# A change to a kernel

A Trainium2 kernel in raw Bass. Each change is traced through the code before it is run; then its result is given, and at the end why.

## The inputs

From the reference program:

~~~python
kernel_name = 'mk_gnn_resnorm_d1_gnn_r64_4a1ac7'
_drawn_inputs = setup_inputs
def setup_inputs(seed: int=0):
    np.random.seed(seed)
    _w = jnp.asarray
    def _rec_inputs():
        import jax
        import jax.numpy as jnp
        _gk = jax.random.key(seed)
        x = -0.0006008 + 1.001 * jax.random.normal(jax.random.fold_in(_gk, 1), (100000, 256), jnp.float32)
        src = jax.random.randint(jax.random.fold_in(_gk, 2), (25000,), 0, 100000, jnp.int32)
        dst = jnp.minimum((100000 * jax.random.uniform(jax.random.fold_in(_gk, 3), (25000,)) ** 2.0).astype(jnp.int32), 99999)
        _o = jnp.argsort(dst, stable=True)
        src = src[_o]
        dst = dst[_o]
        return (x, src, dst)
    x, src, dst = _rec_inputs()
    def _L0_gnn_setup():
        import jax, jax.numpy as jnp
        import numpy as np
        N, E, D = (10000, 5000, 256)
        key = jax.random.key(seed)
        k1, k2, k3, k4 = jax.random.split(key, 4)
        x = jax.random.normal(k1, (N, D), dtype=jnp.float32)
        edge_index = jax.random.randint(k2, (2, E), 0, N, dtype=jnp.int64)
        s = 1.0 / np.sqrt(D)
        w1 = jax.random.uniform(k3, (D, D), dtype=jnp.float32, minval=-s, maxval=s)
        b1 = jnp.zeros((D,), dtype=jnp.float32)
        w2 = jax.random.uniform(k4, (D, D), dtype=jnp.float32, minval=-s, maxval=s)
        b2 = jnp.zeros((D,), dtype=jnp.float32)
        return {'x': x, 'edge_index': edge_index, 'w1': w1, 'b1': b1, 'w2': w2, 'b2': b2}
    _L0_gnn_all = _L0_gnn_setup()
    _L0_gnn_in = {k: v for k, v in _L0_gnn_all.items() if k in ('w1', 'b1', 'w2', 'b2')}
    del _L0_gnn_all
    return {'x': x, 'src': src, 'dst': dst, 'L0_gnn_w1': _L0_gnn_in['w1'], 'L0_gnn_b1': _L0_gnn_in['b1'], 'L0_gnn_w2': _L0_gnn_in['w2'], 'L0_gnn_b2': _L0_gnn_in['b2']}
def setup_inputs(seed=0):
    import zlib
    import numpy as np
    out = dict(_drawn_inputs(seed))
    spreads = {'L0_gnn_b1': (0.0, 0.1), 'L0_gnn_b2': (0.0, 0.1)}
    factors = {}
    for name, (base, spread) in spreads.items():
        noise = np.random.default_rng([zlib.crc32(name.encode()), seed]).standard_normal(out[name].shape)
        drawn = base * np.exp(spread * noise) if base else spread * noise
        out[name] = jnp.asarray(drawn.astype(out[name].dtype))
    for name, factor in factors.items():
        out[name] = (out[name] * factor).astype(out[name].dtype)
    return out
~~~

## The kernel

This version passes the check below. Parts that the changes do not touch are left out, as marked.

~~~python
from contextlib import ExitStack
import concourse.bass as bass
from concourse import mybir
P = 128
ALU = mybir.AluOpType
ACT = mybir.ActivationFunctionType
F32 = mybir.dt.float32
F32R = mybir.dt.float32r
BF16 = mybir.dt.bfloat16
F16 = mybir.dt.float16
I32 = mybir.dt.int32
U = 6
class Step:
    def __init__(self, turn, k):
        self.turn, self.k = turn, k
    def plus(self, n):
        return Step(self.turn, self.k + n)
    def slot(self, slots):
        return self.k % slots
    def within(self, groups):
        return not isinstance(self.turn, int) or 0 <= self.k < groups
    def has(self, n):
        if isinstance(self.turn, int):
            return self.k >= n
        assert U + self.k >= n, "not so in the loop's first turn"
        return True
    def loops(self):
        return not isinstance(self.turn, int)
    def last(self, groups):
        return isinstance(self.turn, int) and self.k == groups - 1
    def times(self, per, more=0):
        return self.turn * (U * per) + (self.k * per + more)
    def visits(self, slots, per):
        return self.turn * (U // slots * per) + (self.k // slots + 1) * per
def steps(engine, body, groups, ahead, behind):
    turns = (groups - ahead) // U
    for n in range(-ahead, U):
        body(Step(0, n))
    with engine.Fori(1, turns) as turn:
        for k in range(U):
            body(Step(turn, k))
    for n in range(turns * U, groups + behind):
        body(Step(0, n))
def gnn_kernel(nc, x, src, dst, w1, b1, w2, b2, out):
    N, D = x.shape
    E, = src.shape
    KD = D // P
    J = 4
    ROWS = J * P
    EG = -(-E // ROWS)
    EP = EG * ROWS
    ET = EG * J
    NG = -(-N // ROWS)
    TAIL = (N - (NG - 1) * ROWS) // J
    NC = NG * J
    QE = 2 * P
    Q = EP // QE
    SHIFT_P, SHIFT_G = 2, 9
    DIGIT = 8
# ... lines 60 to 70 stand in the diff
        def sem(name):
# ... lines 72 to 81 stand in the diff
        b1c = sb("b1c", [P, KD])
        b2row = sb("b2row", [P, D])
        b2parts = sb("b2parts", [P, D], F32R)
        ones = sb("ones", [P, P], F32R)
        onesf = sb("onesf", [P, P])
        below = sb("below", [P, P])
        ident = sb("ident", [P, P])
        b2zero = sb("b2zero", [P, D])
        b2high = sb("b2high", [P, D], F32R)
        onesc = onesf[:, 0:1]
        eps = sb("eps", [P, 1])
# ... lines 93 to 120 stand in the diff
        group_sum = sb("group_sum", [P, NG])
        dst_now = sb("dst_now", [P, NX, J], I32)
        row_now = sb("row_now", [P, 3, J], I32)
        onesg = sb("onesg", [P, NG])
        onese = sb("onese", [P, ET])
        group_scan = sb("group_scan", [P, NG])
        base = sb("base", [P, NG])
        rowf = sb("rowf", [P, NG, J])
        row_idx = sb("row_idx", [P, NC], I32)
        xs = sb("xs", [P, NX, J, D])
# ... lines 131 to 137 left out
        onep, onec = sb("onep", [P, NO, J, P], BF16), sb("onec", [P, NO, J, NC], BF16)
        ys = sb("ys", [P, NY, J, D])
# ... lines 140 to 142 left out
        def over(ring, shape, dt, at=0):
            size = 1
            for n in shape:
                size *= n
            flat = ring[:].rearrange("p " + "abc"[:len(ring.shape) - 1].replace("", " ").strip() + " -> p ("
                                     + "abc"[:len(ring.shape) - 1].replace("", " ").strip() + ")").bitcast(dt)
            names = "abcd"[:len(shape)].replace("", " ").strip()
# ... lines 150 to 157 stand in the diff
        hid_ps = ps("hid_ps", [P, KD, ROWS])
        out_ps = ps("out_ps", [P, J, D])
# ... lines 160 to 198 stand in the diff
        n_agg = [sem(f"n_agg{n}") for n in range(NA)]
        n_xa, n_turned, n_high, n_xt = sem("n_xa"), sem("n_turned"), sem("n_high"), sem("n_xt")
        n_layer1, n_relu, n_hh, n_hl, n_layer2 = (
            sem("n_layer1"), sem("n_relu"), sem("n_hh"), sem("n_hl"), sem("n_layer2"))
        n_y, n_nmean, n_sq, n_std, n_rstd, n_out = (
            sem("n_y"), sem("n_nmean"), sem("n_sq"), sem("n_std"), sem("n_rstd"), sem("n_out"))
        n_stored = [sem(f"n_stored{n}") for n in range(NY)]
# ... lines 206 to 208 left out
        out_groups = out[0:(NG - 1) * ROWS, :].rearrange("(g p j) d -> g p j d", p=P, j=J)
        x_tail = x[N - full:N, :].rearrange("(p j) d -> p j d", j=J)
# ... lines 211 to 216 stand in the diff
        def group(view, step):
            i = step.times(1)
            return view[i] if isinstance(i, int) else view[bass.ds(i, 1)].rearrange("a p j d -> p (a j) d")
# ... lines 220 to 240 stand in the diff
            def edges(i):
                if i.has(0) and i.within(EG):
                    if i.has(NM):
                        sp.wait_ge(e_scan, i.times(KD, KD * (1 - NM)))
# ... lines 245 to 247 left out
                    sp.dma_start(same[:, n, :], row.broadcast_to([P, ROWS])).then_inc(e_same[n], 16)
                m = i.plus(-NM)
                if m.has(0) and m.within(EG):
                    sp.wait_ge(e_agg, m.times(1, 1))
                    sp.dma_start(group(agg_groups, m), ys[:, m.slot(NY), :, :]).then_inc(e_stored[m.slot(NY)], 16)
            steps(sp, edges, EG, 1, NM)
            def nodes(i):
                if i.has(0) and i.within(NG):
                    n = i.slot(NX)
                    if i.has(NX):
                        sp.wait_ge(n_y, i.times(1, 1 - NX))
                    elif i.k == 0:
                        sp.wait_ge(e_turned, EG)
                    if i.last(NG):
                        sp.dma_start(xs[0:TAIL, n, :, :], x_tail).then_inc(n_x[n], 16)
                    else:
                        sp.dma_start(xs[:, n, :, :], group(x_groups, i)).then_inc(n_x[n], 16)
                m = i.plus(-NX)
                if m.has(0) and m.within(NG):
                    sp.wait_ge(n_out, m.times(1, 1))
                    if m.last(NG):
                        sp.dma_start(out_tail, ys[0:TAIL, m.slot(NY), :, :]).then_inc(n_stored[m.slot(NY)], 16)
                    else:
                        sp.dma_start(group(out_groups, m), ys[:, m.slot(NY), :, :]).then_inc(n_stored[m.slot(NY)], 16)
            steps(sp, nodes, NG, 1, NX)
            for n in range(NY):
# ... lines 274 to 282 stand in the diff
            pool.memset(onese[:], 1.0)
            pool.memset(ident[:], 0.0)
            pool.memset(carry_col[:], 0.0)
            pool.memset(carry_scan[:], 0.0)
            pool.memset(b2zero[:], 0.0)
            pool.iota(iota_i[:], pattern=[[1, max(NC, HOT)]], base=0, channel_multiplier=0)
# ... lines 289 to 296 stand in the diff
            pool.affine_select(out=below[:], in_=onesf[:], compare_op=ALU.is_gt, fill=0.0, base=0,
                               pattern=[[1, P]], channel_multiplier=-1)
            pool.tensor_copy(iota_c[:], iota_i[:, 0:NC])
            pool.tensor_copy(iota_p[:], iota_i[:, 0:P])
            pool.tensor_copy(edge_q[:], edge_qi[:]).then_inc(s_iota, 1)
# ... lines 302 to 307 stand in the diff
                    n = i.slot(NX)
# ... lines 309 to 315 stand in the diff
                        pool.indirect_dma_start(
                            xs[:, n, j, :], None, x,
                            bass.IndirectOffsetOnAxis(ap=dst_now[:, n, j:j + 1], axis=0)).then_inc(e_x[n], 16)
            steps(pool, edges, EG, 1, 0)
            pool.wait_ge(t_rows, 1)
            for n in range(NY):
                pool.wait_ge(e_stored[n], 16 * len(range(n, EG, NY)))
            def nodes(i):
                if i.has(0) and i.within(NG):
                    n = i.slot(NA)
                    if i.has(NA):
                        pool.wait_ge(n_xa, i.times(1, 1 - NA))
# ... lines 328 to 330 left out
                    pool.sem_inc(n_issue, 1)
                    for j in range(J):
                        pool.indirect_dma_start(
                            aggs[:, n, j, :], None, agg_rows,
                            bass.IndirectOffsetOnAxis(ap=row_now[:, n, j:j + 1], axis=0),
                            bounds_check=EP - 1, oob_is_err=False).then_inc(n_agg[n], 16)
# ... lines 337 to 342 left out
        def layer1(m, n):
            parts = [(w, v, k) for k in range(KD) for w, v in ((w1h, xth), (w1l, xth), (w1h, xtl))]
# ... lines 345 to 348 left out
        def layer2(n, with_b2):
            parts = [(v, w, k) for k in range(KD) for v, w in ((hh, w2h), (hh, w2l), (hl, w2h))]
            for j in range(J):
                if with_b2:
                    nc.tensor.matmul(out_ps[:, j, :], ones[:], b2parts[:], start=True, stop=False)
                for at, (v, w, k) in enumerate(parts):
                    last = nc.tensor.matmul(out_ps[:, j, :], v[:, n, k, j * P:(j + 1) * P], w[:, k, :],
                                            start=(at == 0 and not with_b2), stop=(at == len(parts) - 1))
            return last
# ... lines 358 to 368 stand in the diff
                        pe.wait_ge(a_hot[d], i.times(1, 1))
                        for j in range(J):
# ... lines 371 to 377 left out
                pe.matmul(hid_ps[:, 1, 0:chunks], onesf[:], digit_total[:, 0:chunks], start=True, stop=True).then_inc(a_prefix[d], 1)
                pe.wait_ge(a_starts[d], 1)
                def place_edges(i):
                    m = i.plus(1)
                    if m.within(EG):
                        pe.wait_ge(b_hot[d], m.times(1, 1))
                        if m.has(1):
                            pe.wait_ge(b_copied[d], m.times(1))
# ... lines 386 to 389 left out
                        last.then_inc(b_turned[d], 1)
                    if i.has(0) and i.within(EG):
                        n = i.slot(2)
                        pe.wait_ge(b_copied[d], i.times(1, 1))
                        if i.has(1):
                            pe.wait_ge(b_masked[d], i.times(1))
                        for j in range(J):
                            for c in range(chunks):
# ... lines 398 to 441 stand in the diff
                    pe.wait_ge(e_x[j.slot(NX)], j.visits(NX, 16 * J))
                    if j.has(1):
                        pe.wait_ge(e_xt, j.times(1))
                    transposes(xs, j.slot(NX)).then_inc(e_turned, 1)
                if i.has(0) and i.within(EG):
                    pe.wait_ge(e_xt, i.times(1, 1))
                    for m in range(KD):
# ... lines 449 to 462 stand in the diff
                    if m.has(1):
# ... lines 464 to 472 stand in the diff
                    pe.wait_ge(n_xa, j.times(1, 1))
                    if j.has(1):
# ... lines 475 to 490 left out
        def _(act):
# ... lines 492 to 554 left out
        def _(dve):
            chain = [0]
            def then(ins):
                chain[0] += 1
# ... lines 559 to 567 stand in the diff
            dve.tensor_copy(w2h[:], w2f[:])
            dve.tensor_copy(b2parts[:], b2zero[:])
            then(dve.tensor_copy(b2high[:], b2row[:]))
            dve.tensor_copy(b2parts[0:1, :], b2row[0:1, :])
# ... lines 572 to 592 stand in the diff
                    return last
                def count_digits(i):
                    if i.has(0) and i.within(EG):
# ... lines 596 to 602 stand in the diff
                    counts = cnt_ps[:, c // 2, c % 2 * ET:(c % 2 + 1) * ET]
                    last = dve.tensor_tensor_scan(digit_scan[:, c, :], onese[:], counts, 0.0, ALU.mult, ALU.add)
                then(last)
                dve.tensor_copy(digit_total[:, 0:chunks], digit_scan[:, 0:chunks, ET - 1]).then_inc(a_total[d], 1)
# ... lines 607 to 612 left out
                for c in range(1, chunks):
                    for before in range(c):
                        then(dve.tensor_tensor(digit_base[:, c:c + 1], digit_base[:, c:c + 1],
                                               hid_ps[:, 1, before:before + 1], ALU.add))
# ... lines 617 to 623 stand in the diff
                def place_edges(i):
                    m = i.plus(1)
                    if m.within(EG):
                        if m.has(2):
                            dve.wait_ge(b_turned[d], m.times(1, -1))
                        one_hot(m, m.slot(2)).then_inc(b_hot[d], 1)
                    if i.has(0) and i.within(EG):
                        dve.wait_ge(b_equal[d], i.times(1, 1))
                        if i.has(2):
                            dve.wait_ge(b_place[d], i.times(1, -1))
# ... lines 634 to 679 stand in the diff
            dve.wait_ge(s_row_turned, 1)
            then(dve.tensor_copy(carry_row[0:1, :], out_ps[0:1, 0, 0:P]))
# ... lines 682 to 686 left out
            dve.scalar_tensor_tensor(run_q[0:Q, :], run_q[0:Q, :], 1.0, edge_q[0:Q, :], ALU.add,
# ... lines 688 to 700 stand in the diff
                    dve.wait_ge(e_layer2, m.times(1, 1))
                    if m.has(NY):
                        dve.wait_ge(e_stored[m.slot(NY)], m.plus(-NY).visits(NY, 16))
# ... lines 704 to 709 left out
                if m.has(0) and m.within(EG):
                    s = m.slot(2)
                    dve.wait_ge(e_same[m.slot(NM)], m.visits(NM, 16))
                    if m.has(2):
                        dve.wait_ge(e_hh, m.times(1, -1))
                    for h in range(KD):
# ... lines 716 to 720 left out
                        dve.tensor_tensor_scan(hsum[:, s, h, :], same[:, m.slot(NM), :], hid[:, s, h, :], before,
# ... lines 722 to 734 stand in the diff
                if m.has(0) and m.within(EG):
                    dve.wait_ge(e_hh, m.times(1, 1))
# ... lines 737 to 765 stand in the diff
                    n = m.slot(NY)
                    dve.wait_ge(n_layer2, m.times(1, 1))
                    if m.has(NY):
                        dve.wait_ge(n_stored[n], m.plus(-NY).visits(NY, 16))
# ... lines 770 to 774 left out
                    dve.tensor_scalar(nmean[:, n, :], ysum[:, n, :], -1.0 / D, None, ALU.mult).then_inc(n_nmean, 1)
                m = i.plus(-1)
                if m.has(0) and m.within(NG):
                    s = m.slot(2)
                    dve.wait_ge(n_hh, m.times(1, 1))
                    dve.tensor_tensor(hl[:, s, :, :], hid[:, s, :, :], hh[:, s, :, :].bitcast(F32),
                                      ALU.subtract).then_inc(n_hl, 1)
# ... lines 782 to 822 left out
~~~

## The check

Each version is built for the chip and then run in the instruction-level simulator with its race detector on. The run must end, and the outputs must be finite and agree with the reference within bounds. A version can fail by a data race, a semaphore race, a deadlock, NaN or inf, wrong values, a read of memory that it has not written, or a refusal by the build. The simulator fills memory that was never written with NaN and refuses most reads of bytes that still belong to an earlier tile.

## Change 1, to the kernel above

~~~diff
--- before.py
+++ after.py
@@ -60,11 +60,9 @@
     LOW = 1 << DIGIT
     CHUNKS = (LOW // P, -(-(N // LOW + 1) // P))
     HOT = max(CHUNKS) * P
-    DLOW = 9
-    VALS = 4
     EPS = 1e-5
     assert D == KD * P and J == 1 << SHIFT_P and ROWS == 1 << SHIFT_G and TAIL * J == N - (NG - 1) * ROWS
-    assert Q <= P and HOT <= 512 and ET * 2 <= 512 and N < 1 << (DLOW + 11) and NG * ROWS > N
+    assert Q <= P and HOT <= 512 and ET * 2 <= 512 and EP < 1 << 16 and N < 1 << 24 and NG * ROWS > N
     with ExitStack() as ctx:
         def sb(name, shape, dt=F32):
             return ctx.enter_context(nc.sbuf_tensor(name, shape, dt))
@@ -72,10 +70,10 @@
             return ctx.enter_context(nc.semaphore(name))
         def ps(name, shape, dt=F32):
             return ctx.enter_context(nc.psum_tensor(name, shape, dt))
-        src_line = nc.dram_tensor("src_line", (EP,), F32, kind="Internal").ap()
+        moved = [nc.dram_tensor(f"moved{d}", (EP, 2), I32, kind="Internal").ap() for d in range(2)]
         same_row = nc.dram_tensor("same_row", (EP,), F32, kind="Internal").ap()
         agg_rows = nc.dram_tensor("agg_rows", (EP, D), F32, kind="Internal").ap()
-        NX, NA, NY, NM, NO = U, 3, 3, 3, 2
+        NX, NA, NY, NM, NO, NP = U, 3, 3, 3, 2, 3
         w1f, w2f = sb("w1f", [P, KD, D]), sb("w2f", [P, KD, D])
         w1h, w1l = sb("w1h", [P, KD, D], F32R), sb("w1l", [P, KD, D], F32R)
         w2h, w2l = sb("w2h", [P, KD, D], F32R), sb("w2l", [P, KD, D], F32R)
@@ -93,28 +91,25 @@
         iota_p = sb("iota_p", [P, P], F16)
         iota_c = sb("iota_c", [P, NC], F16)
         iota_i = sb("iota_i", [P, max(NC, HOT)], I32)
-        src_q, dst_q = sb("src_q", [P, QE], I32), sb("dst_q", [P, QE], I32)
-        src_qf, dst_qf, same_q, prev_q = (sb(n, [P, QE]) for n in ("src_qf", "dst_qf", "same_q", "prev_q"))
+        src_t, dst_t = sb("src_t", [P, ET], I32), sb("dst_t", [P, ET], I32)
+        pair = sb("pair", [P, ET, 2], I32)
+        pair_q, prev_q = sb("pair_q", [P, QE, 2], I32), sb("prev_q", [P, QE, 2], I32)
+        src_qf, dst_qf, same_q = sb("src_qf", [P, QE]), sb("dst_qf", [P, QE]), sb("same_q", [P, QE])
         run_q = sb("run_q", [P, QE])
         edge_q, edge_qi = sb("edge_q", [P, QE]), sb("edge_qi", [P, QE], I32)
         start_q = sb("start_q", [P, QE])
         carry_col, carry_row, carry_scan = sb("carry_col", [P, P]), sb("carry_row", [P, P]), sb("carry_scan", [P, P])
-        src_t = sb("src_t", [P, ET], I32)
-        dst_t = sb("dst_t", [P, ET], I32)
-        srcf_t = sb("srcf_t", [P, ET])
         cnt_t = sb("cnt_t", [P, ET])
         part_i, col_i, col_lo = (sb(n, [P, ET], I32) for n in ("part_i", "col_i", "col_lo"))
         part_t, col_t = sb("part_t", [P, ET]), sb("col_t", [P, ET])
-        vals = [sb(f"vals{n}", [P, VALS, ET]) for n in range(3)]
+        digit_i, digit = sb("digit_i", [P, ET], I32), sb("digit", [P, ET])
         equal = sb("equal", [P, 2, J, P], BF16)
-        place_low, place = sb("place_low", [P, 2, J]), sb("place", [P, 2, J], I32)
-        place_i, place_f = sb("place_i", [P, 2, 2, J], I32), sb("place_f", [P, 2, 2, J])
-        hot_p = sb("hot_p", [P, 2, J, P], F16)
+        place_now, pair_now = sb("place_now", [P, NP, J], I32), sb("pair_now", [P, NP, J, 2], I32)
         digit_total = sb("digit_total", [P, HOT // P])
         digit_base = sb("digit_base", [P, HOT // P])
         starts = sb("starts", [P, HOT // P, ET, 2], BF16)
         belowb, identb = sb("belowb", [P, P], BF16), sb("identb", [P, P], BF16)
-        ones_col, low_one = sb("ones_col", [P, 1], BF16), sb("low_one", [P, 2], BF16)
+        ones_col = sb("ones_col", [P, 1], BF16)
         iota_h = sb("iota_h", [P, HOT], F16)
         count = sb("count", [P, NG, J])
         upto = sb("upto", [P, NG, J])
@@ -150,8 +145,6 @@
             return flat[:, at:at + size].rearrange(f"p ({names}) -> p {names}", **dict(zip("abcd", shape)))
         hot = over(hsum, [2, J, HOT], BF16)
         hot_turned = over(hid, [2, HOT // P, J * P], BF16)
-        hot_t = over(xs, [2, J, VALS, ET], F16)
-        vals_i = over(ys, [VALS, ET], I32)
         digit_scan, digit_before = (over(xa, [HOT // P, ET], F32, n * HOT // P * ET) for n in range(2))
         start_i, start_part = (over(aggs, [HOT // P, ET], I32, n * HOT // P * ET) for n in range(2))
         xt_ps = ps("xt_ps", [P, KD, ROWS])
@@ -160,39 +153,40 @@
         cnt_ps = ps("cnt_ps", [P, 2, ROWS])
         turned_ps = xt_ps[:].rearrange("p k r -> p (k r)").bitcast(BF16).rearrange("p (c r) -> p c r", r=J * P)
         equal_ps = hid_ps[:, 0, :].rearrange("p (j e) -> p j e", j=J)
-        place_ps = hid_ps[:, 1, 0:2 * J * 2].rearrange("p (n j v) -> p n j v", n=2, j=J)
+        place_ps = cnt_ps[:, :, 0:J]
         below4 = belowb[:, None, :].broadcast_to([P, J, P])
-        moved_ps = out_ps[:].rearrange("p (a b) d -> p a (b d)", a=2)[:, :, 0:2 * ET]
+        node_ps = out_ps[:].rearrange("p (a b) d -> p a (b d)", a=2)
         def digit_count(c, t):
             at = c % 2 * ET + t
             return cnt_ps[:, c // 2, at:at + 1] if isinstance(t, int) else cnt_ps[:, c // 2, bass.ds(at, 1)]
-        def start_of(c, t):
-            return starts[:, c, t, :] if isinstance(t, int) else starts[:, c, bass.ds(t, 1), :].rearrange("p a v -> p (a v)")
+        def start_of(c, t, v):
+            part = starts[:, c, t, v:v + 1] if isinstance(t, int) else starts[:, c, bass.ds(t, 1), v]
+            return part
         HC = NC // 2
         s_pads = sem("s_pads")
         s_weights, s_lists = sem("s_weights"), sem("s_lists")
         s_const, s_iota, s_split = sem("s_const"), sem("s_iota"), sem("s_split")
-        s_read, s_turned, s_vals = sem("s_read"), sem("s_turned"), sem("s_vals")
         a_hot, a_counted, a_total, a_prefix, a_starts = (
             [sem(f"{n}{d}") for d in range(2)] for n in ("a_hot", "a_counted", "a_total", "a_prefix", "a_starts"))
-        b_hot, b_turned, b_copied, b_equal, b_masked, b_place, b_moved, b_moves = (
+        b_hot, b_turned, b_copied, b_equal, b_masked, b_place, b_now = (
             [sem(f"{n}{d}") for d in range(2)]
-            for n in ("b_hot", "b_turned", "b_copied", "b_equal", "b_masked", "b_place", "b_moved", "b_moves"))
-        s_sorted, s_key_rows, s_key_copied, s_line, s_prev = (
-            sem("s_sorted"), sem("s_key_rows"), sem("s_key_copied"), sem("s_line"), sem("s_prev"))
-        s_sort_ops, b_ops = sem("s_sort_ops"), [sem(f"b_ops{d}") for d in range(2)]
+            for n in ("b_hot", "b_turned", "b_copied", "b_equal", "b_masked", "b_place", "b_now"))
+        b_moved = [[sem(f"b_moved{d}_{n}") for n in range(NP)] for d in range(2)]
+        s_rows, s_read, s_turned = ([sem(f"{n}{d}") for d in range(2)] for n in ("s_rows", "s_read", "s_turned"))
+        s_sorted = sem("s_sorted")
+        s_sort_ops = sem("s_sort_ops")
         s_row_ops, s_row_turned, s_row_copied, s_cols = (
             sem("s_row_ops"), sem("s_row_turned"), sem("s_row_copied"), sem("s_cols"))
         s_same_out = sem("s_same_out")
         e_idx = sem("e_idx")
-        e_issue, n_issue = sem("e_issue"), sem("n_issue")
+        b_issue, e_issue, n_issue = sem("b_issue"), sem("e_issue"), sem("n_issue")
         e_x = [sem(f"e_x{n}") for n in range(NX)]
         e_same = [sem(f"e_same{n}") for n in range(NM)]
         e_turned, e_high, e_xt = sem("e_turned"), sem("e_high"), sem("e_xt")
         e_layer1, e_relu, e_scan, e_hh, e_hl = sem("e_layer1"), sem("e_relu"), sem("e_scan"), sem("e_hh"), sem("e_hl")
         e_layer2, e_agg = sem("e_layer2"), sem("e_agg")
         e_stored = [sem(f"e_stored{n}") for n in range(NY)]
-        e_onehot, e_counted = sem("e_onehot"), sem("e_counted")
+        c_onehot, c_counted = sem("c_onehot"), sem("c_counted")
         t_ops, t_sums, t_rows = sem("t_ops"), sem("t_sums"), sem("t_rows")
         n_x = [sem(f"n_x{n}") for n in range(NX)]
         n_zero = sem("n_zero")
@@ -211,6 +205,9 @@
         out_tail = out[N - full:N, :].rearrange("(p j) d -> p j d", j=J)
         agg_groups = agg_rows.rearrange("(g j p) d -> g p j d", p=P, j=J)
         same_groups = same_row.rearrange("(g r) -> g r", r=ROWS)
+        def pairs(step):
+            i = step.times(J)
+            return pair[:, i:i + J, :] if isinstance(i, int) else pair[:, bass.ds(i, J), :]
         def columns(table, step):
             i = step.times(J)
             return table[:, i:i + J] if isinstance(i, int) else table[:, bass.ds(i, J)]
@@ -220,21 +217,22 @@
         @block.sync
         def _(sp):
             sp.wait_ge(s_pads, 1)
-            whole = E // QE
-            rest = E - whole * QE
-            for tile, lst in ((src_q, src), (dst_q, dst)):
-                sp.dma_start(tile[0:whole, :], lst[0:whole * QE].rearrange("(q r) -> q r", r=QE)).then_inc(s_lists, 16)
-                sp.dma_start(tile[whole:whole + 1, 0:rest], lst[whole * QE:E].rearrange("(q r) -> q r", q=1)).then_inc(s_lists, 16)
+            whole = E // ET
+            rest = E - whole * ET
+            for tile, lst in ((src_t, src), (dst_t, dst)):
+                sp.dma_start(tile[0:whole, :], lst[0:whole * ET].rearrange("(p t) -> p t", t=ET)).then_inc(s_lists, 16)
+                sp.dma_start(tile[whole:whole + 1, 0:rest], lst[whole * ET:E].rearrange("(p t) -> p t", p=1)).then_inc(s_lists, 16)
             for tile, w in ((w1f, w1), (w2f, w2)):
                 sp.dma_start(tile[:], w.rearrange("(k p) n -> p k n", p=P)).then_inc(s_weights, 16)
             for k in range(KD):
                 sp.dma_start(b1c[:, k:k + 1], b1[k * P:(k + 1) * P].rearrange("(p a) -> p a", a=1)).then_inc(s_weights, 16)
             sp.dma_start(b2row[:], b2.rearrange("(a n) -> a n", a=1).broadcast_to([P, D])).then_inc(s_weights, 16)
-            sp.wait_ge(s_key_copied, 1)
-            sp.dma_start(src_line.rearrange("(q r) -> q r", r=QE), src_qf[0:Q, :]).then_inc(s_line, 16)
-            sp.wait_ge(s_line, 16)
-            sp.dma_start(prev_q[0:1, 1:QE], src_line[0:QE - 1].rearrange("(q r) -> q r", q=1)).then_inc(s_prev, 16)
-            sp.dma_start(prev_q[1:Q, :], src_line[QE - 1:EP - 1].rearrange("(q r) -> q r", r=QE)).then_inc(s_prev, 16)
+            for d in range(2):
+                for n in range(NP):
+                    sp.wait_ge(b_moved[d][n], 16 * J * len(range(n, EG, NP)))
+                sp.dma_start(pair_q[0:Q, :, :], moved[d].rearrange("(q r) v -> q r v", r=QE)).then_inc(s_rows[d], 16)
+            sp.dma_start(prev_q[0:1, 1:QE, :], moved[1][0:QE - 1, :].rearrange("(q r) v -> q r v", q=1)).then_inc(s_rows[1], 16)
+            sp.dma_start(prev_q[1:Q, :, :], moved[1][QE - 1:EP - 1, :].rearrange("(q r) v -> q r v", r=QE)).then_inc(s_rows[1], 16)
             sp.wait_ge(s_row_ops, 1)
             sp.dma_start(same_row.rearrange("(q r) -> q r", r=QE), same_q[0:Q, :]).then_inc(s_same_out, 16)
             sp.wait_ge(s_same_out, 16)
@@ -274,9 +272,9 @@
                 sp.wait_ge(n_stored[n], 16 * len(range(n, NG, NY)))
         @block.gpsimd
         def _(pool):
-            pool.memset(src_q[:], N)
-            pool.memset(dst_q[:], 0)
-            pool.memset(prev_q[0:1, 0:1], -1.0).then_inc(s_pads, 1)
+            pool.memset(src_t[:], N)
+            pool.memset(dst_t[:], 0)
+            pool.memset(prev_q[0:1, 0:1, :], -1).then_inc(s_pads, 1)
             pool.memset(onesf[:], 1.0)
             pool.memset(eps[:], EPS)
             pool.memset(onesg[:], 1.0)
@@ -289,8 +287,6 @@
             pool.iota(edge_qi[:], pattern=[[1, QE]], base=0, channel_multiplier=QE).then_inc(s_iota, 1)
             pool.wait_ge(s_iota, 1)
             pool.memset(ones_col[:], 1.0)
-            pool.memset(low_one[:, 0:1], 0.0)
-            pool.memset(low_one[:, 1:2], 1.0)
             pool.tensor_copy(iota_h[:], iota_i[:, 0:HOT])
             pool.affine_select(out=ident[:], in_=ident[:], compare_op=ALU.not_equal, fill=1.0, base=0,
                                pattern=[[-1, P]], channel_multiplier=1)
@@ -302,6 +298,17 @@
             pool.wait_ge(s_iota, 2)
             pool.tensor_copy(belowb[:], below[:])
             pool.tensor_copy(identb[:], ident[:]).then_inc(s_const, 1)
+            for d in range(2):
+                def move(i):
+                    if i.has(0) and i.within(EG):
+                        n = i.slot(NP)
+                        pool.wait_ge(b_now[d], i.times(1, 1))
+                        pool.sem_inc(b_issue, 1)
+                        for j in range(J):
+                            pool.indirect_dma_start(
+                                moved[d], bass.IndirectOffsetOnAxis(ap=place_now[:, n, j:j + 1], axis=0),
+                                pair_now[:, n, j, :], None).then_inc(b_moved[d][n], 16)
+                steps(pool, move, EG, 1, 0)
             pool.wait_ge(s_sorted, 1)
             def edges(i):
                 if i.has(0) and i.within(EG):
@@ -309,7 +316,7 @@
                     if i.has(NX):
                         pool.wait_ge(e_turned, i.times(1, 1 - NX))
                         pool.wait_ge(e_x[n], i.plus(-NX).visits(NX, 16 * J))
-                    pool.tensor_copy(dst_now[:, n, :], columns(dst_t, i)).then_inc(e_idx, 1)
+                    pool.tensor_copy(dst_now[:, n, :], pairs(i)[:, :, 1]).then_inc(e_idx, 1)
                     pool.wait_ge(e_idx, i.times(1, 1))
                     pool.sem_inc(e_issue, 1)
                     for j in range(J):
@@ -358,11 +365,6 @@
         @block.tensor
         def _(pe):
             pe.wait_ge(s_const, 1)
-            pe.wait_ge(s_read, 1)
-            for n, rows in enumerate((src_qf, dst_qf)):
-                for h in range(QE // P):
-                    last = pe.transpose(xt_ps[:, h, n * Q:(n + 1) * Q], rows[0:Q, h * P:(h + 1) * P], ident[0:Q, 0:Q])
-            last.then_inc(s_turned, 1)
             for d, chunks in enumerate(CHUNKS):
                 def count_digits(i):
                     if i.has(0) and i.within(EG):
@@ -398,44 +400,44 @@
                                 tile = hot_turned[:, n, c, j * P:(j + 1) * P]
                                 last = pe.matmul(equal_ps[:, j, :], tile, tile, start=(c == 0), stop=(c == chunks - 1))
                         last.then_inc(b_equal[d], 1)
-                    m = i.plus(-1)
-                    if m.has(0) and m.within(EG):
-                        n = m.slot(2)
-                        pe.wait_ge(b_moves[d], m.times(1, 1))
-                        for j in range(J):
-                            for v in range(0, VALS, 2):
-                                last = pe.matmul(moved_ps[:, v // 2, :], hot_p[:, n, j, :],
-                                                 hot_t[:, n, j, v:v + 2, :].rearrange("p v t -> p (v t)"),
-                                                 start=(not m.loops() and m.k == 0 and j == 0),
-                                                 stop=(m.last(EG) and j == J - 1), skip_group_check=True)
-                        last.then_inc(b_moved[d], 1)
-                    if i.has(0) and i.within(EG):
-                        n = i.slot(2)
+                        if d == 0:
+                            pe.wait_ge(c_onehot, i.times(1, 1))
+                            for j in range(J):
+                                for h in range(2):
+                                    last = pe.matmul(node_ps[:, h, 0:HC], onep[:, i.slot(NO), j, :],
+                                                     onec[:, i.slot(NO), j, h * HC:(h + 1) * HC],
+                                                     start=(not i.loops() and i.k == 0 and j == 0),
+                                                     stop=(i.last(EG) and j == J - 1), skip_group_check=True)
+                            last.then_inc(c_counted, 1)
                         pe.wait_ge(b_masked[d], i.times(1, 1))
                         if i.has(2):
-                            pe.wait_ge(b_moves[d], i.times(1, -1))
+                            pe.wait_ge(b_now[d], i.times(1, -1))
                         for j in range(J):
                             for c in range(chunks):
-                                pe.matmul(place_ps[:, n, j, :], hot_turned[:, n, c, j * P:(j + 1) * P],
-                                          start_of(c, i.times(J, j)), start=(c == 0), stop=False)
-                            last = pe.matmul(place_ps[:, n, j, :], equal[:, n, j, :], low_one[:], start=False, stop=True)
+                                for v in range(2):
+                                    pe.matmul(place_ps[:, n, j:j + 1], hot_turned[:, n, c, j * P:(j + 1) * P],
+                                              start_of(c, i.times(J, j), v), start=(c == 0 and v == 0), stop=False)
+                            last = pe.matmul(place_ps[:, n, j:j + 1], equal[:, n, j, :], ones_col[:], start=False, stop=True)
                         last.then_inc(b_place[d], 1)
-                steps(pe, place_edges, EG, 1, 1)
-            pe.wait_ge(s_sorted, 1)
-            keys = srcf_t[:].rearrange("p (q h) -> p h q", h=QE // P)
-            for h in range(QE // P):
-                last = pe.transpose(xt_ps[0:Q, h, 0:P], keys[:, h, :], ident[:])
-            last.then_inc(s_key_rows, 1)
+                steps(pe, place_edges, EG, 1, 0)
+                pe.wait_ge(s_read[d], 1)
+                for n, rows in enumerate((src_qf, dst_qf)):
+                    for h in range(QE // P):
+                        last = pe.transpose(xt_ps[:, h, n * Q:(n + 1) * Q], rows[0:Q, h * P:(h + 1) * P], ident[0:Q, 0:Q])
+                last.then_inc(s_turned[d], 1)
+            pe.wait_ge(t_sums, 1)
+            pe.matmul(cnt_ps[:, 0, 0:NG], below[:], group_sum[:], start=True, stop=True)
+            pe.matmul(cnt_ps[:, 1, 0:NG], onesf[:], group_sum[:], start=True, stop=True).then_inc(t_sums, 1)
             pe.wait_ge(s_row_copied, 1)
             pe.transpose(out_ps[:, 0, 0:P], carry_col[:], ident[:]).then_inc(s_row_turned, 1)
             pe.wait_ge(s_row_copied, 2)
             pe.transpose(out_ps[:, 2, 0:P], carry_scan[:], ident[:]).then_inc(s_row_turned, 1)
             pe.wait_ge(s_row_copied, 3)
             for h in range(QE // P):
-                last = pe.transpose(xt_ps[:, h, 0:Q], run_q[0:Q, h * P:(h + 1) * P], ident[0:Q, 0:Q])
+                last = pe.transpose(cnt_ps[:, h, 0:Q], run_q[0:Q, h * P:(h + 1) * P], ident[0:Q, 0:Q])
             last.then_inc(s_row_turned, 1)
             pe.wait_ge(s_split, 1)
-            pe.wait_ge(s_cols, 1)
+            pe.wait_ge(s_sorted, 1)
             def edges(i):
                 j = i.plus(1)
                 if j.within(EG):
@@ -449,14 +451,6 @@
                         if i.has(1):
                             pe.wait_ge(e_relu, i.times(KD, m + 1 - KD))
                         layer1(m, i.slot(2)).then_inc(e_layer1, 1)
-                    pe.wait_ge(e_onehot, i.times(1, 1))
-                    for j in range(J):
-                        for h in range(2):
-                            last = pe.matmul(cnt_ps[:, h, 0:HC], onep[:, i.slot(NO), j, :],
-                                             onec[:, i.slot(NO), j, h * HC:(h + 1) * HC],
-                                             start=(not i.loops() and i.k == 0 and j == 0),
-                                             stop=(i.last(EG) and j == J - 1), skip_group_check=True)
-                    last.then_inc(e_counted, 1)
                 m = i.plus(-2)
                 if m.has(0) and m.within(EG):
                     pe.wait_ge(e_hl, m.times(1, 1))
@@ -464,9 +458,6 @@
                         pe.wait_ge(e_agg, m.times(1))
                     layer2(m.slot(2), False).then_inc(e_layer2, 1)
             steps(pe, edges, EG, 1, 2)
-            pe.wait_ge(t_sums, 1)
-            pe.matmul(xt_ps[:, 0, 0:NG], below[:], group_sum[:], start=True, stop=True)
-            pe.matmul(xt_ps[:, 1, 0:NG], onesf[:], group_sum[:], start=True, stop=True).then_inc(t_sums, 1)
             def nodes(i):
                 j = i.plus(1)
                 if j.within(NG):
@@ -559,9 +550,6 @@
                 ins.then_inc(s_sort_ops, 1)
                 dve.wait_ge(s_sort_ops, chain[0])
             dve.wait_ge(s_const, 1)
-            dve.wait_ge(s_lists, 64)
-            dve.tensor_copy(src_qf[0:Q, :], src_q[0:Q, :])
-            dve.tensor_copy(dst_qf[0:Q, :], dst_q[0:Q, :]).then_inc(s_read, 1)
             dve.wait_ge(s_weights, 16 * (3 + KD))
             dve.tensor_copy(ones[:], onesf[:])
             dve.tensor_copy(w1h[:], w1f[:])
@@ -572,21 +560,37 @@
             dve.tensor_tensor(b2parts[32:33, :], b2row[32:33, :], b2high[32:33, :].bitcast(F32), ALU.subtract)
             dve.tensor_tensor(w1l[:], w1f[:], w1h[:].bitcast(F32), ALU.subtract)
             dve.tensor_tensor(w2l[:], w2f[:], w2h[:].bitcast(F32), ALU.subtract).then_inc(s_split, 1)
-            dve.wait_ge(s_turned, 1)
-            for n, tiles in enumerate((src_t, dst_t)):
-                for h in range(QE // P):
-                    last = dve.tensor_copy(tiles[:].rearrange("p (q h) -> p q h", h=QE // P)[:, :, h],
-                                           xt_ps[:, h, n * Q:(n + 1) * Q])
-            then(last)
-            dve.tensor_single_scalar(vals_i[:, 0, :], src_t[:], DIGIT, ALU.logical_shift_right)
-            dve.tensor_single_scalar(vals_i[:, 1, :], src_t[:], LOW - 1, ALU.bitwise_and)
-            dve.tensor_single_scalar(vals_i[:, 2, :], dst_t[:], DLOW, ALU.logical_shift_right)
-            then(dve.tensor_single_scalar(vals_i[:, 3, :], dst_t[:], (1 << DLOW) - 1, ALU.bitwise_and))
-            dve.tensor_copy(vals[0][:], vals_i[:]).then_inc(s_vals, 1)
+            dve.wait_ge(s_lists, 64)
+            dve.tensor_scalar(part_i[:], src_t[:], SHIFT_P, P - 1, ALU.logical_shift_right, ALU.bitwise_and)
+            dve.tensor_scalar(col_i[:], src_t[:], SHIFT_G, SHIFT_P, ALU.logical_shift_right, ALU.logical_shift_left)
+            dve.tensor_scalar(col_lo[:], src_t[:], J - 1, None, ALU.bitwise_and)
+            dve.tensor_copy(pair[:, :, 0], src_t[:])
+            then(dve.tensor_copy(pair[:, :, 1], dst_t[:]))
+            dve.tensor_copy(part_t[:], part_i[:])
+            then(dve.tensor_tensor(col_t[:], col_i[:], col_lo[:], ALU.add))
+            def node_table():
+                then(dve.tensor_copy(upto[:, :, 0], count[:, :, 0]))
+                for j in range(1, J):
+                    then(dve.tensor_tensor(upto[:, :, j], upto[:, :, j - 1], count[:, :, j], ALU.add))
+                dve.tensor_copy(group_sum[:], upto[:, :, J - 1]).then_inc(t_sums, 1)
+                then(dve.tensor_scalar(count[:], count[:], 0.0, float(1 << 20), ALU.is_equal, ALU.mult))
+                then(dve.scalar_tensor_tensor(rowf[:], upto[:], -1.0, count[:], ALU.add, ALU.add))
+                dve.wait_ge(t_sums, 2)
+                then(dve.tensor_tensor_scan(group_scan[:], onesg[:], cnt_ps[:, 1, 0:NG], 0.0, ALU.mult, ALU.add))
+                then(dve.tensor_tensor(base[:], group_scan[:], cnt_ps[:, 1, 0:NG], ALU.subtract))
+                then(dve.tensor_tensor(base[:], base[:], cnt_ps[:, 0, 0:NG], ALU.add))
+                for j in range(J):
+                    last = dve.tensor_tensor(rowf[:, :, j], rowf[:, :, j], base[:], ALU.add)
+                then(last)
+                dve.tensor_copy(row_idx[:].rearrange("p (g j) -> p g j", j=J), rowf[:]).then_inc(t_rows, 1)
             for d, chunks in enumerate(CHUNKS):
-                mine, digit = vals[d], 1 - d
+                if d == 0:
+                    then(dve.tensor_single_scalar(digit_i[:], pair[:, :, 0], LOW - 1, ALU.bitwise_and))
+                else:
+                    then(dve.tensor_single_scalar(digit_i[:], pair[:, :, 0], DIGIT, ALU.logical_shift_right))
+                then(dve.tensor_copy(digit[:], digit_i[:]))
                 def one_hot(i, n):
-                    digits = columns(mine[:, digit, :], i)
+                    digits = columns(digit, i)
                     for j in range(J):
                         last = dve.tensor_scalar(hot[:, n, j, 0:chunks * P], iota_h[:, 0:chunks * P], digits[:, j:j + 1],
                                                  None, ALU.is_equal)
@@ -596,7 +600,6 @@
                         if i.has(2):
                             dve.wait_ge(a_counted[d], i.times(1, -1))
                         one_hot(i, i.slot(2)).then_inc(a_hot[d], 1)
-                dve.wait_ge(s_vals, d + 1)
                 steps(dve, count_digits, EG, 1, 0)
                 dve.wait_ge(a_counted[d], EG)
                 for c in range(chunks):
@@ -617,7 +620,7 @@
                 for c in range(chunks):
                     last = dve.tensor_scalar(start_i[:, c, :], digit_before[:, c, :], digit_base[:, c:c + 1], None, ALU.add)
                 then(last)
-                then(dve.tensor_single_scalar(start_part[:, 0:chunks, :], start_i[:, 0:chunks, :], 8, ALU.logical_shift_right))
+                then(dve.tensor_single_scalar(start_part[:, 0:chunks, :], start_i[:, 0:chunks, :], 0xFF00, ALU.bitwise_and))
                 then(dve.tensor_copy(starts[:, 0:chunks, :, 0], start_part[:, 0:chunks, :]))
                 then(dve.tensor_single_scalar(start_part[:, 0:chunks, :], start_i[:, 0:chunks, :], 255, ALU.bitwise_and))
                 dve.tensor_copy(starts[:, 0:chunks, :, 1], start_part[:, 0:chunks, :]).then_inc(a_starts[d], 1)
@@ -634,46 +637,48 @@
                         dve.tensor_tensor(equal[:, i.slot(2), :, :], equal_ps, below4, ALU.mult).then_inc(b_masked[d], 1)
                     m = i.plus(-1)
                     if m.has(0) and m.within(EG):
-                        n = m.slot(2)
+                        n = m.slot(NP)
                         dve.wait_ge(b_place[d], m.times(1, 1))
-                        dve.tensor_copy(place_low[:, n, :], place_ps[:, n, :, 1]).then_inc(b_ops[d], 1)
-                        dve.wait_ge(b_ops[d], m.times(4, 1))
-                        dve.scalar_tensor_tensor(place[:, n, :], place_ps[:, n, :, 0], 256.0, place_low[:, n, :],
-                                                 ALU.mult, ALU.add).then_inc(b_ops[d], 1)
-                        dve.wait_ge(b_ops[d], m.times(4, 2))
-                        dve.tensor_single_scalar(place_i[:, n, 0, :], place[:, n, :], P - 1, ALU.bitwise_and)
-                        dve.tensor_single_scalar(place_i[:, n, 1, :], place[:, n, :], 7, ALU.logical_shift_right).then_inc(b_ops[d], 1)
-                        dve.wait_ge(b_ops[d], m.times(4, 3))
-                        dve.tensor_copy(place_f[:, n, :, :], place_i[:, n, :, :]).then_inc(b_ops[d], 1)
-                        dve.wait_ge(b_ops[d], m.times(4, 4))
-                        if m.has(2):
-                            dve.wait_ge(b_moved[d], m.times(1, -1))
-                        moving = [columns(mine[:, v, :], m) for v in range(VALS)]
+                        if m.has(NP):
+                            dve.wait_ge(b_moved[d][n], m.plus(-NP).visits(NP, 16 * J))
+                        dve.tensor_copy(pair_now[:, n, :, :], pairs(m))
+                        dve.tensor_copy(place_now[:, n, :], place_ps[:, m.slot(2), :]).then_inc(b_now[d], 1)
+                    if d == 0 and i.has(0) and i.within(EG):
+                        n = i.slot(NO)
+                        if i.has(NO):
+                            dve.wait_ge(c_counted, i.times(1, 1 - NO))
+                        parts, cols = columns(part_t, i), columns(col_t, i)
                         for j in range(J):
-                            dve.tensor_scalar(hot_p[:, n, j, :], iota_p[:], place_f[:, n, 0, j:j + 1], None, ALU.is_equal)
-                            for v in range(VALS):
-                                last = dve.tensor_scalar(hot_t[:, n, j, v, :], iota_c[:, 0:ET], place_f[:, n, 1, j:j + 1],
-                                                         moving[v][:, j:j + 1], ALU.is_equal, ALU.mult)
-                        last.then_inc(b_moves[d], 1)
+                            dve.tensor_scalar(onep[:, n, j, :], iota_p[:], parts[:, j:j + 1], None, ALU.is_equal)
+                            last = dve.tensor_scalar(onec[:, n, j, :], iota_c[:], cols[:, j:j + 1], None, ALU.is_equal)
+                        last.then_inc(c_onehot, 1)
                 steps(dve, place_edges, EG, 1, 1)
-                dve.wait_ge(b_moved[d], EG)
-                dve.tensor_copy(vals[d + 1][:].rearrange("p (a v) t -> p a (v t)", a=2), moved_ps).then_inc(s_vals, 1)
-            dve.wait_ge(s_vals, 3)
-            done = vals[2]
-            dve.scalar_tensor_tensor(srcf_t[:], done[:, 0, :], float(LOW), done[:, 1, :], ALU.mult, ALU.add)
-            dve.scalar_tensor_tensor(src_t[:], done[:, 0, :], float(LOW), done[:, 1, :], ALU.mult, ALU.add)
-            dve.scalar_tensor_tensor(dst_t[:], done[:, 2, :], float(1 << DLOW), done[:, 3, :],
-                                     ALU.mult, ALU.add).then_inc(s_sorted, 1)
-            dve.wait_ge(s_key_rows, 1)
-            dve.tensor_copy(src_qf[0:Q, :].rearrange("q (h r) -> q h r", r=P), xt_ps[0:Q, :, 0:P]).then_inc(s_key_copied, 1)
-            dve.wait_ge(s_key_copied, 1)
+                if d == 0:
+                    dve.wait_ge(c_counted, EG)
+                    flat = count[:].rearrange("p g j -> p (g j)")
+                    for h in range(2):
+                        last = dve.tensor_copy(flat[:, h * HC:(h + 1) * HC], node_ps[:, h, 0:HC])
+                    then(last)
+                else:
+                    node_table()
+                dve.wait_ge(s_rows[d], 16 if d == 0 else 48)
+                dve.tensor_copy(src_qf[0:Q, :], pair_q[0:Q, :, 0])
+                dve.tensor_copy(dst_qf[0:Q, :], pair_q[0:Q, :, 1]).then_inc(s_read[d], 1)
+                dve.wait_ge(s_turned[d], 1)
+                tiles = pair[:].rearrange("p (q h) v -> p q h v", h=QE // P)
+                for n in range(2):
+                    for h in range(QE // P):
+                        last = dve.tensor_copy(tiles[:, :, h, n], xt_ps[:, h, n * Q:(n + 1) * Q])
+                if d == 0:
+                    then(last)
+                else:
+                    last.then_inc(s_sorted, 1)
             chain[0] = 0
             def then(ins):
                 chain[0] += 1
                 ins.then_inc(s_row_ops, 1)
                 dve.wait_ge(s_row_ops, chain[0])
-            dve.wait_ge(s_prev, 32)
-            then(dve.tensor_tensor(same_q[0:Q, :], prev_q[0:Q, :], src_qf[0:Q, :], ALU.is_equal))
+            then(dve.tensor_tensor(same_q[0:Q, :], prev_q[0:Q, :, 0], pair_q[0:Q, :, 0], ALU.is_equal))
             then(dve.scalar_tensor_tensor(start_q[0:Q, :], same_q[0:Q, :], 0.0, edge_q[0:Q, :], ALU.is_equal, ALU.mult))
             then(dve.tensor_tensor_scan(run_q[0:Q, :], start_q[0:Q, :], start_q[0:Q, :], 0.0, ALU.max, ALU.max))
             dve.tensor_copy(carry_col[0:Q, 0:1], run_q[0:Q, QE - 1:QE]).then_inc(s_row_copied, 1)
@@ -688,13 +693,8 @@
                                      ALU.add).then_inc(s_row_copied, 1)
             dve.wait_ge(s_row_turned, 3)
             for h in range(QE // P):
-                last = dve.tensor_copy(cnt_t[:].rearrange("p (q h) -> p q h", h=QE // P)[:, :, h], xt_ps[:, h, 0:Q])
-            last.then_inc(s_cols, 1)
-            dve.tensor_scalar(part_i[:], src_t[:], SHIFT_P, P - 1, ALU.logical_shift_right, ALU.bitwise_and)
-            dve.tensor_scalar(col_i[:], src_t[:], SHIFT_G, SHIFT_P, ALU.logical_shift_right, ALU.logical_shift_left)
-            then(dve.tensor_scalar(col_lo[:], src_t[:], J - 1, None, ALU.bitwise_and))
-            dve.tensor_copy(part_t[:], part_i[:])
-            then(dve.tensor_tensor(col_t[:], col_i[:], col_lo[:], ALU.add))
+                last = dve.tensor_copy(cnt_t[:].rearrange("p (q h) -> p q h", h=QE // P)[:, :, h], cnt_ps[:, h, 0:Q])
+            then(last)
             def edges(i):
                 m = i.plus(-3)
                 if m.has(0) and m.within(EG):
@@ -722,13 +722,6 @@
                                                ALU.mult, ALU.add).then_inc(e_scan, 1)
                 j = i.plus(1)
                 if j.within(EG):
-                    if j.has(NO):
-                        dve.wait_ge(e_counted, j.times(1, 1 - NO))
-                    parts, cols = columns(part_t, j), columns(col_t, j)
-                    for t in range(J):
-                        dve.tensor_scalar(onep[:, j.slot(NO), t, :], iota_p[:], parts[:, t:t + 1], None, ALU.is_equal)
-                        last = dve.tensor_scalar(onec[:, j.slot(NO), t, :], iota_c[:], cols[:, t:t + 1], None, ALU.is_equal)
-                    last.then_inc(e_onehot, 1)
                     dve.wait_ge(e_high, j.times(1, 1))
                     dve.tensor_tensor(xtl[:, j.slot(2), :, :], xt_ps[:], xth[:, j.slot(2), :, :].bitcast(F32),
                                       ALU.subtract).then_inc(e_xt, 1)
@@ -737,29 +730,6 @@
                     dve.tensor_tensor(hl[:, s, :, :], hsum[:, s, :, :], hh[:, s, :, :].bitcast(F32),
                                       ALU.subtract).then_inc(e_hl, 1)
             steps(dve, edges, EG, 1, 3)
-            chain[0] = 0
-            def then(ins):
-                chain[0] += 1
-                ins.then_inc(t_ops, 1)
-                dve.wait_ge(t_ops, chain[0])
-            dve.wait_ge(e_counted, EG)
-            flat = count[:].rearrange("p g j -> p (g j)")
-            dve.tensor_copy(flat[:, 0:HC], cnt_ps[:, 0, 0:HC])
-            then(dve.tensor_copy(flat[:, HC:NC], cnt_ps[:, 1, 0:HC]))
-            then(dve.tensor_copy(upto[:, :, 0], count[:, :, 0]))
-            for j in range(1, J):
-                then(dve.tensor_tensor(upto[:, :, j], upto[:, :, j - 1], count[:, :, j], ALU.add))
-            dve.tensor_copy(group_sum[:], upto[:, :, J - 1]).then_inc(t_sums, 1)
-            then(dve.tensor_scalar(count[:], count[:], 0.0, float(1 << 20), ALU.is_equal, ALU.mult))
-            then(dve.scalar_tensor_tensor(rowf[:], upto[:], -1.0, count[:], ALU.add, ALU.add))
-            dve.wait_ge(t_sums, 2)
-            then(dve.tensor_tensor_scan(group_scan[:], onesg[:], xt_ps[:, 1, 0:NG], 0.0, ALU.mult, ALU.add))
-            then(dve.tensor_tensor(base[:], group_scan[:], xt_ps[:, 1, 0:NG], ALU.subtract))
-            then(dve.tensor_tensor(base[:], base[:], xt_ps[:, 0, 0:NG], ALU.add))
-            for j in range(J):
-                last = dve.tensor_tensor(rowf[:, :, j], rowf[:, :, j], base[:], ALU.add)
-            then(last)
-            dve.tensor_copy(row_idx[:].rearrange("p (g j) -> p g j", j=J), rowf[:]).then_inc(t_rows, 1)
             def nodes(i):
                 m = i.plus(-2)
                 if m.has(0) and m.within(NG):
~~~

### Trace

1. The diff in order.
 - Constants: DLOW and VALS go, and the assert changes.
 - DRAM: `src_line` becomes `moved[0..1]`, (EP, 2) I32.
 - SBUF: new `pair`, `pair_q`, `place_now` and `pair_now` (NP=3), `digit`; the `vals`, `hot_p` and `hot_t` overlays go.
 - PSUM: `place_ps` moves from `hid_ps` to `cnt_ps[:, :, 0:J]`; `node_ps` covers both banks of `out_ps`. `start_of` gains `v`.
 - Semaphores: `b_now`, `b_moved[d][n]`, `s_rows`, `s_read`, `s_turned` per d, and `c_onehot`/`c_counted`.
 - sync: lists load as [P, ET]; two pair_q loads; `prev_q` from `moved[1]`.
 - gpsimd: pads, and a scatter loop `move`.
 - tensor: node counting inside pass d=0, transposes per pass, and the `t_sums` matmuls moved before the carry transposes.
 - vector: column setup, `node_table()`, digit extraction, new place step, read-back, row scan; old count blocks go.

2. Shapes: E=25000, EG=49, EP=25088, ET=196, NG=196, NC=784, HC=392, Q=98, QE=256, CHUNKS=(2, 4). List load: whole = 25000//196 = 127 and rest = 108, so 127 rows plus 108 entries. The rest of row 127 keeps the memset value (N for src, 0 for dst), and the loads follow `s_pads`. Every entry is written.

3. Is the place exact? `start_part` now holds `start_i & 0xFF00`, multiples of 256 up to 24832 or 25088, at most 98 times 256: seven significant bits, exact in BF16. The low byte fits eight bits. The accumulation runs c and v with start only at c==0, v==0, then adds `ones_col`. The Trainium skill's PSUM page says a first matmul clears bits over the whole bank and not the data; columns j are finished one after another, so earlier columns keep their values. This closes.

4. Does `place_ps` collide with its reader? Slot n is bank n of `cnt_ps`. PE at i=2 waits `b_now >= 1`, which is DVE's copy of place 0; at i=3 it waits 2. While DVE reads bank (i-1)%2, PE writes bank i%2. The count scan's reads of `cnt_ps` precede `a_starts`, which PE awaits. Closed.

5. Scatter slots. DVE at m=3 waits `b_moved[d][0] >= 64`, since m.plus(-3) is step 0 with one visit of 16*4. In the loop at turn 1, k=0, m is step 5 with k=-1: slot 2, and plus(-3) gives k=-4, so 1*128 + (-2+1)*64 = 64, which is step 2's visit. Right. Pool waits `b_now` i+1 before sending; `b_now` sits on `place_now`, the later of two DVE copies. sync waits for 64*17, 64*16, 64*16, covering 49 groups.

6. Read-back: position q*256 + h*128 + p lands in `tiles[p, q, h]`, so column t = 2q+h and position t*128+p, the order the scan over t assumes. `s_rows[1]` gets 16 from pair_q and 32 from two prev_q loads, 48, as awaited. `prev_q[0, 0]` is -1 from the memset.

7. Does the node counting in d=0 hang? PE at i: `b_equal`, then wait `c_onehot >= i+1`. DVE at i: `b_masked`, place i-1 (PE's step i-1, already issued), then the one-hots of i, waiting `c_counted >= i-1`, i.e. PE's step i-2. For i=0, 1, 2 each wait is met by an earlier PE step. No cycle. start is at k=0, j=0 in each bank, stop at k=48; PE's tail range(48, 49) reaches it. DVE copies `count` after `c_counted >= 49`.

8. The end of pass d=0. DVE takes the `if d == 0` branch, copies the counts, waits `s_rows[0] >= 16`, writes `src_qf` and `dst_qf`, and increments `s_read[0]`. PE, after its place steps, has `pe.wait_ge(s_read[d], 1)`, transposes and increments `s_turned[0]`; DVE waits for it. This pass completes.

9. The end of pass d=1. DVE takes `else: node_table()` before anything that increments `s_read[1]`. Inside, `dve.tensor_copy(group_sum[:], upto[:, :, J - 1]).then_inc(t_sums, 1)` raises `t_sums` to 1. Two more operations follow, then `dve.wait_ge(t_sums, 2)`. Which instruction brings `t_sums` to 2? Only PE's `pe.matmul(cnt_ps[:, 1, 0:NG], onesf[:], group_sum[:], ...).then_inc(t_sums, 1)`.

10. Where is that matmul in PE's order? It and `pe.wait_ge(t_sums, 1)` stand at the indentation of the `for d` loop, after it. The loop body for d=1 ends with `pe.wait_ge(s_read[d], 1)` and the transposes. So PE must first see `s_read[1] >= 1`.

11. Who increments `s_read[1]`? Only `dve.tensor_copy(dst_qf[0:Q, :], pair_q[0:Q, :, 1]).then_inc(s_read[d], 1)`, in DVE's stream after `node_table()` returns its instructions. DVE holds at `t_sums` 1 waiting for 2; PE holds at `s_read[1]` 0 waiting for 1. Could another engine serve either? The diff's sync and gpsimd streams show no increment of these names, and the semaphores are per-name. Could PE's queue overtake? The Trainium skill's TensorE page lets only weight loads be pulled ahead; matmuls stay in program order. The cycle holds on every schedule.

12. Remaining places. Pool then stays at `s_sorted` and sync stays at `s_row_ops`; both follow from the stall. Operands before it: int32 copies, DVE reads of PSUM with one PSUM input, and 4-byte memsets, all legal; PSUM is not touched by gpsimd. `pair_q` is rewritten for d=1 only after `b_moved[1]` is full, long after DVE's d=0 reads. `xt_ps` is rewritten by PE in d=1 only after `b_hot[1]`, which follows DVE's waited copies. No earlier fault shows; the ACT lines are left out.

13. The forecast is a deadlock: DVE in `node_table()` waits for `t_sums` 2, while PE, which must supply it, waits for `s_read[1]` that DVE issues afterwards. It does not depend on timing, and nothing before it is seen to fail.

Verdict before the run: it deadlocks (chance of passing: 3 in 100).

### Result

The version deadlocked.

~~~text
DeadlockException: Deadlock detected!
simulate(): machine quiescent with 46 timeline(s) still parked — deadlock:
  core 0 I-10056: parked on SemWait { wait: SyncWait { sync_type: semaphore, id: 178, ant_name: Some("t_sums"), wait_mode: sem_ge_imm, wait_value: Some(2), wait_reg: None }, receive_overhead_ns: 7 }
  core 0 I-6173: parked on SemWait { wait: SyncWait { sync_type: semaphore, id: 139, ant_name: Some("s_read1"), wait_mode: sem_ge_imm, wait_value: Some(1), wait_reg: None }, receive_overhead_ns: 29 }
[cut]
~~~

## Trying a fix

Steps 9 to 11 found it: `t_sums` wanting 2 is DVE in `node_table()`, and `s_read1` wanting 1 is PE. The printed message is cut. The repair must order PE's sums before that wait; moving them keeps `node_table()` ahead of the read-back.

~~~diff
--- before.py
+++ after.py
@@ -421,4 +421,8 @@
                         last.then_inc(b_place[d], 1)
                 steps(pe, place_edges, EG, 1, 0)
+                if d == 1:
+                    pe.wait_ge(t_sums, 1)
+                    pe.matmul(cnt_ps[:, 0, 0:NG], below[:], group_sum[:], start=True, stop=True)
+                    pe.matmul(cnt_ps[:, 1, 0:NG], onesf[:], group_sum[:], start=True, stop=True).then_inc(t_sums, 1)
                 pe.wait_ge(s_read[d], 1)
                 for n, rows in enumerate((src_qf, dst_qf)):
@@ -426,7 +430,4 @@
                         last = pe.transpose(xt_ps[:, h, n * Q:(n + 1) * Q], rows[0:Q, h * P:(h + 1) * P], ident[0:Q, 0:Q])
                 last.then_inc(s_turned[d], 1)
-            pe.wait_ge(t_sums, 1)
-            pe.matmul(cnt_ps[:, 0, 0:NG], below[:], group_sum[:], start=True, stop=True)
-            pe.matmul(cnt_ps[:, 1, 0:NG], onesf[:], group_sum[:], start=True, stop=True).then_inc(t_sums, 1)
             pe.wait_ge(s_row_copied, 1)
             pe.transpose(out_ps[:, 0, 0:P], carry_col[:], ident[:]).then_inc(s_row_turned, 1)
~~~

PE now needs only `t_sums` 1, which DVE raises before it waits for 2, so `node_table()` ends and `s_read[1]` follows. The sums overwrite `cnt_ps` after DVE's last place copy, since `group_sum` is written later on DVE, and the carry transposes use `cnt_ps` only after `node_table()` has read it. No count changes. The remaining risk is a fault after the stall, in the row scan or the edge loop, that this run never reached. Chance of passing: 85 in 100.

The patched version passed the check.

The run confirms the reordering, and the check found no second fault behind the stall; the patched version was not run on a chip. The patch cures the cycle and gives up nothing of the change. Calling `node_table()` after the read-back on the Vector engine should also break the cycle, though it was not run, so the try's "must order PE's sums before that wait" is too strong. The forecast's "the carry transposes use `cnt_ps`" is false: those of `carry_col` and `carry_scan` write `out_ps`; the `run_q` transposes write `cnt_ps`.

## Why change 1 failed

The deciding rule is that an engine runs its waits in program order and nothing behind a blocked wait; it comes from the code and the message. Before the change the table code and its two matmuls both came after `steps(..., edges, ...)`, so the two orders agreed. The Trainium skill's hang page names unsatisfiable semaphore waits as a cause of hangs, so a chip would hang too.

The trace in hindsight. Steps 9 to 11 decided it and hold. Step 7's words "For i=0, 1, 2 each wait is met by an earlier PE step" are loose: `i.has(NO)` with NO = 2 leaves i=0 and i=1 with no `c_counted` wait, and of the three only i=2 waits, for 1. The conclusion there stands. Step 1 calls `vals` and `hot_p` overlays, but both had their own `sb(...)` tensors; of the three names only `hot_t` was made by `over`, and nothing rests on this. The other counts recompute: 127 rows and 108 entries, 64 for slot 2 at turn 1, 17/16/16 visits, 48 for `s_rows[1]`. The patched version's pass bears out the conclusions of steps 3 to 7 under the simulator; step 12's remark on `xt_ps` leans partly on left-out lines.

To carry over. When a wait or an increment moves in one engine's stream, list the handshakes of all the engines concerned in program order. For each wait, follow the increment that it needs back through the waits in front of that increment, and check that the chain never returns to the first wait.
